# A change to a kernel

A Trainium2 kernel in raw Bass. Each change is traced through the code before it is run; then its result is given, and at the end why.

## The inputs

From the reference program:

~~~python
kernel_name = 'mk_gps_d1_gnn_r8_d37a01'
~~~

The reference program's inputs, by name, type and shape:

~~~text
x: float32 [6250, 256]
src: int32 [100000]
dst: int32 [100000]
L0_gnn_W_w: float32 [256, 256]
L0_gnn_W_b: float32 [256]
L0_gnn_a_w: float32 [512]
L0_gnn_a_b: float32 [1]
L0_mix_Wq: float32 [256, 256]
L0_mix_Wkv: float32 [512, 256]
L0_mix_Wproj: float32 [256, 256]
L0_mix_bproj: float32 [256]
L0_ffn_router_w: float32 [8, 256]
L0_ffn_w1: float32 [8, 256, 256]
L0_ffn_b1: float32 [8, 256]
L0_ffn_w2: float32 [8, 256, 256]
L0_ffn_b2: float32 [8, 256]
~~~

## The kernel

This version passes the check below. Parts that the changes do not touch are left out, as marked.

~~~python
from contextlib import ExitStack
import concourse.bass as bass
from concourse import mybir
F32 = mybir.dt.float32
I32 = mybir.dt.int32
U16 = mybir.dt.uint16
BF16 = mybir.dt.bfloat16
F16 = mybir.dt.float16
ALU = mybir.AluOpType
ACT = mybir.ActivationFunctionType
AX = mybir.AxisListType
P = 128
ds = bass.ds
def graph_layer(nc, x, src, dst, W_w, W_b, a_w, a_b, Wq, Wkv, Wproj, bproj, router_w, w1, b1, w2, b2, out):
    N, D = x.shape
    E = src.shape[0]
    X = router_w.shape[0]
    H = 8
    DH = D // H
# ... lines 20 to 25 left out
    assert EFULL == P - 1 and EREST > 0
# ... lines 27 to 37 left out
    for a, z in COLS:
        BATCH.append(BATCH[-1] + (z - a) // NC)
# ... lines 40 to 51 left out
    assert QT * P * CH + P < 32768 and BC // 2 <= P and BC % 2 == 0
    assert TT <= 256 and N <= 7 * 1024 and CW * W <= 512
    U7 = max(u for u in range(1, 8) if W % u == 0)
    TW = D + 2
# ... lines 56 to 62 left out
    with ExitStack() as ctx:
# ... lines 64 to 70 left out
        def part(*shape):
# ... lines 72 to 75 left out
            assert place[0] <= W * TW
# ... lines 77 to 94 left out
        assert free + 6 * NB * P <= 2 * W * P
# ... lines 96 to 99 left out
        x_rows = [big[:, free + n * 2 * (D + 1):free + (n + 1) * 2 * (D + 1)].rearrange("p (j c) -> p j c", j=2)
                  for n in range(2)]
        assert X * D <= 4 * PE_ * D and free + 4 * (D + 1) <= 2 * W * P
# ... lines 103 to 107 left out
        wwx = sb("wwx", [P, 2, TW])
        wkvT = sb("wkvT", [P, 2, 2 * D])
# ... lines 110 to 114 left out
        ident = sb("ident", [P, P])
        onesf = sb("onesf", [P, P])
        before = sb("before", [P, P])
# ... lines 118 to 132 left out
        for k in (TT, P, P, P):
            hots.append([])
            for _ in range(2):
                hots[-1].append(big[:, free:free + k * NC // 2].bitcast(F16).rearrange("p (i r u) -> p i r u", i=NC // 2, u=2))
                free += k * NC // 2
        assert free <= 2 * W * P
# ... lines 139 to 147 left out
        assert T % 2 == 0
# ... lines 149 to 192 left out
        def piece(*shape, dt=F32, of=None):
            n = 1
            for k in shape:
                n *= k
            size = n if dt in (F32, I32) else -(-n // 2)
            a, at[0] = at[0], at[0] + size
            assert at[0] <= SCR
            v = scr[:, a:a + size]
            if dt is not F32:
                v = v.bitcast(dt)[:, 0:n]
            if len(shape) > 1:
                names = [f"d{k}" for k in range(len(shape))]
                v = v.rearrange(f"p ({' '.join(names)}) -> p {' '.join(names)}", **dict(zip(names, shape)))
            return v
        def pairs(a, n, of=None):
            if of is None:
# ... lines 209 to 214 left out
        assert TG * P <= T + T // 2 and TG <= 8 and TT <= 4 * NG
        HC = BC // 2
        srank, si, ai, bi = piece(BC), piece(BC, dt=I32), piece(BC, dt=I32), piece(BC, dt=I32)
        th, ph = piece(BC, dt=F16), piece(BC, dt=F16)
        colt = piece(2, W, dt=F16)[0:HC]
        vi, vhi, vlo = (piece(BC, dt=I32)[0:W] for _ in range(3))
        vh, vl = (piece(BC, dt=F16)[0:W] for _ in range(2))
        lbd, lbc = piece(W)[0:W], piece(1)[0:W]
        chunks = piece(W, dt=I32)
        chunkf, total, delta = piece(W), piece(W), piece(W)
        steps_ = piece(W + 1)
        adst, asrc, wbb, bpb, prod = piece(D), piece(D), piece(TW), piece(D), piece(D)
# ... lines 227 to 229 left out
        xn = [piece(D + 1) for _ in range(XR)]
        TR = 4
# ... lines 232 to 234 left out
        assert TR * TW + XR * D <= 10 * D
# ... lines 236 to 239 left out
        assert NBL * TT <= T
        node = piece(T, dt=I32)
        startw, stw, inw = (tiles[0:64, T + T // 2 + TT + n * NG:T + T // 2 + TT + (n + 1) * NG] for n in range(3))
        assert TT + 3 * NG <= 4 * NG + 2
        at[0] = 0
        Shi = [piece(NC // 2, P, 2, dt=F16) for _ in range(2)]
        Slo = [piece(NC // 2, P, 2, dt=F16) for _ in range(2)]
        U = piece(D + 1)
        extra = at[0]
        x_cols = [piece(2, 2 * P) for _ in range(2)]
        ev, rv = piece(2, 2 * P), piece(2, 2 * P)
# ... lines 251 to 257 stand in the diff
        place[0] = 0
        G = part(GR, GT, TW)
        Gh = work[:, 0:GR * GT * TW].bitcast(F16).rearrange("p (r j c) -> p r j c", r=GR, j=GT)
        def tiled(n=1):
            return part(n * NC * P // 2).bitcast(F16)
        hot = [tiled().rearrange("p (i r u) -> p i r u", i=NC // 2, u=2) for _ in range(2)]
        V = tiled().rearrange("p (i r u) -> p i r u", i=NC // 2, u=2)
        OT = tiled().rearrange("p (j e) -> p j e", j=ST)
        hh = part(D)
        extra = place[0]
        mm_ = part(2, D)
        qd = part(2, 2 * P)
# ... lines 270 to 280 stand in the diff
        mloc = sb("mloc", [P, GS])
        mx = sb("mx", [P, 2, GS + 1])
        cc = sb("cc", [P, GS])
        dR = sb("dR", [P, 2, GS])
        gg = sb("gg", [P, 4, GS])
        s1 = sb("s1", [P, ST])
        s2 = sb("s2", [P, ST])
        s3 = sb("s3", [P, ST])
# ... lines 289 to 299 left out
        bank = [ctx.enter_context(nc.psum_tensor(f"bank{n}", [P, 512], F32)) for n in range(8)]
        loaded = {n: sem("loaded_" + n) for n in ("edges", "neighbours", "x", "raw", "weights", "experts0", "experts1", "b2", "list")}
# ... lines 302 to 307 left out
        (s_hot, s_col, s_colsb, s_base, s_v, s_rank, s_max, s_b, s_a, s_a1, s_a2, s_perm, s_rec, s_dest,
         s_turned, s_list) = (sem("s_" + k) for k in (
             "hot", "col", "colsb", "base", "v", "rank", "max", "b", "a", "a1", "a2", "perm", "rec", "dest",
             "turned", "list"))
# ... lines 312 to 315 left out
        (n_xn, n_xt, n_xnT, n_wh, n_fd, n_hi, n_less, n_lo, n_bias, n_sum, n_mean, n_var, n_ones) = (
            sem("n_" + k) for k in ("xn", "xt", "xnT", "wh", "fd", "hi", "less", "lo", "bias", "sum", "mean", "var",
# ... lines 318 to 326 left out
        (k_ps, k_raw, k_kk, k_sum, g_sb, g_ps, g_T, c_psum, c_mask, c_ksum, c_mps, c_m) = (
            sem(k) for k in ("k_ps", "k_raw", "k_kk", "k_sum", "g_sb", "g_ps", "g_T", "c_psum", "c_mask", "c_ksum",
                             "c_mps", "c_m"))
        a_q, a_raw, a_qT, a_den, a_rec, a_rt, a_rsb, a_ex, a_qd, a_pj, a_x = (
            sem("a_" + k) for k in ("q", "raw", "qT", "den", "rec", "rt", "rsb", "ex", "qd", "pj", "x"))
# ... lines 332 to 343 left out
        assert NG <= 512
        NB0 = 10
        NODE_AT = {NB0 + w * (BATCH[-1] - 1 - NB0) // (W - 1): w for w in range(W)}
        assert len(NODE_AT) == W and max(NODE_AT) < BATCH[-1]
        BASES_AT = 4
        assert BATCH[1] > NB0 > BASES_AT
        VT = bank[0][:, :].bitcast(F16)
        def spread_of(s):
            return bank[2][:, 0:2 * ST].rearrange("p (j c) -> p j c", c=2)
        PW = -(-W // 2)
        of_pair = [min(2, W - 2 * p) for p in range(PW)]
        EARLY, FIRST_EARLY = 6, 3
# ... lines 356 to 362 stand in the diff
            return 7 if p % 2 == 0 else (4 if p < EARLY else 1)
        NBAT = -(-W // NB)
        of_batch = [min(NB, W - NB * b) for b in range(NBAT)]
        F_AT, at_ = [], max(A_AT) + 9
        for b in range(NBAT):
            whole = -(-(NB * b + of_batch[b]) * NG // (W - 1)) if b + 1 < NBAT else NG
# ... lines 369 to 374 stand in the diff
        S_END = max(ADD_AT) + 1
        FIRST = {F_AT[b]: b for b in range(NBAT)}
        def slot(b, e):
            return b * X + e
        def halves(b):
            return [(j, min(2, of_batch[b] - j)) for j in range(0, of_batch[b], 2)]
        HALF0 = [0]
        for b in range(NBAT):
            HALF0.append(HALF0[-1] + X * len(halves(b)))
        def half_index(b, e, h):
            return HALF0[b] + e * len(halves(b)) + h
        Y_BANK = (7, 1)
# ... lines 387 to 392 left out
        def _(sp):
            a = FROM
            for n, (arr, buf) in enumerate(((src, srci), (dst, dsti))):
# ... lines 396 to 410 left out
            sp.dma_start(wwx[:, :, 0:D], W_w.rearrange("(h p) c -> p h c", p=P)).then_inc(loaded["weights"], 16)
# ... lines 412 to 440 left out
            def turned_rows(load, p):
                for j in range(of_pair[p]):
# ... lines 443 to 446 left out
            def node_rows(p):
                for j in range(of_pair[p]):
                    w = 2 * p + j
                    sp.dma_start(x_rows[p % 2][:, j, :], normed_rows[w * P:(w + 1) * P, :]
# ... lines 451 to 463 left out
            sp.dma_start(listed_t[:, 0:full, :, :].rearrange("p g e c -> p g (e c)"),
                         binned[0:full * P * (P // CH), :].rearrange("(g p k) c -> p g (k c)", p=P, k=P // CH)
                         ).then_inc(loaded["list"], 16)
            if T % P:
                sp.dma_start(listed_t[0:T % P, full, :, :].rearrange("p e c -> p (e c)"),
                             binned[full * P * (P // CH):DUMP, :].rearrange("(p k) c -> p (k c)", k=P // CH)
                             ).then_inc(loaded["list"], 16)
# ... lines 471 to 473 left out
            for s in range(-1, NS):
# ... lines 475 to 487 left out
                    if n > 1:
                        sp.wait_ge(w_hi, n - 1)
                        sp.wait_ge(w_lo, n - 1)
                    sp.dma_start(stages[n % 2], wn[e:e + PE_].rearrange("e (h p) f -> p e h f", p=P)
                                 ).then_inc(loaded[f"experts{n % 2}"], 16)
                if s == B2_AT:
                    sp.wait_ge(w_hi, 2 * PIECES)
                    sp.wait_ge(w_lo, 2 * PIECES)
# ... lines 496 to 503 stand in the diff
                    turned_rows(PW + p, p)
            wid = sp.alloc_register("wid_out")
            for b in range(NBAT):
                sp.wait_ge(m_add, half_index(b, X - 1, len(halves(b)) - 1) + 1)
                for j in range(of_batch[b]):
                    r = b * NB + j
                    if r < W - 1:
                        sp.reg_load(wid, wids[0:1, r:r + 1])
# ... lines 512 to 515 left out
            for i in range(2):
                sp.wait_ge(m_out[i], 16 * sum(of_batch[i::2]))
        @block.gpsimd
        def _(pool):
# ... lines 520 to 532 left out
            pool.memset(ident[:, :], 0.0).then_inc(masks, 1)
# ... lines 534 to 541 left out
            pool.affine_select(out=ident[:, :], in_=ident[:, :], compare_op=ALU.not_equal, fill=1.0, base=0,
# ... lines 543 to 550 left out
            for b, (a, z) in enumerate(COLS):
                n = (z - a) // 2
                pool.wait_ge(s_v, b + 1)
                if b:
                    pool.wait_ge(s_max, -(-(COLS[b - 1][1] - COLS[b - 1][0]) // CW) + sum(
                        -(-(zz - aa) // CW) for aa, zz in COLS[:b - 1]))
                for k, of in enumerate((vh, vl)):
                    pool.dma_start(vrow[k:k + 1, 0:2 * n * W].rearrange("a (w c) -> a w c", w=W),
                                   of[:, 0:2 * n]).then_inc(s_row[b % 2], 16)
# ... lines 560 to 580 left out
        def _(act):
            for n, o in enumerate((wqT[:, :, 0:P], wqT[:, :, P:D], wkvT[:, :, 0:P], wkvT[:, :, P:2 * P],
                                   wkvT[:, :, 2 * P:3 * P], wkvT[:, :, 3 * P:4 * P], wpT[:, :, 0:P],
                                   wpT[:, :, P:D])):
                act.wait_ge(wt_ps, n + 1)
                act.copy(o, bank[n][:, 0:D].rearrange("p (h c) -> p h c", h=2)).then_inc(wt_sb, 1)
            act.wait_ge(wt_ps, 9)
            act.copy(rwT[:, :, :], bank[0][:, 0:2 * X].rearrange("p (h c) -> p h c", h=2)).then_inc(wt_sb, 1)
            act.copy(b1c[:, :, :], bank[0][:, 2 * X:4 * X].rearrange("p (h e) -> p h e", h=2)).then_inc(wt_sb, 1)
            act.wait_ge(consts, CONSTS)
            act.activation(lessh[:, :], ident[:, :], ACT.Copy, scale=-1.0).then_inc(n_ones, 1)
# ... lines 592 to 608 left out
            def normed(i):
# ... lines 610 to 613 left out
                if i < XR:
                    act.copy(xn[r][:, D:D + 1], valid[:, 0:1])
                if i == W - 1:
                    act.copy(xn[r][:, D:D + 1], valid[:, i:i + 1])
                act.activation(xn[r][:, 0:D], xs[:, i, :], ACT.Identity, bias=nb[:, i:i + 1], scale=rs[:, i:i + 1]
                               ).then_inc(n_xn, 1)
            def turned_norm(i):
# ... lines 621 to 624 left out
                act.copy(xnT[i % XR], bank[3][:, 0:D].rearrange("p (h c) -> p h c", h=2)).then_inc(n_xnT, 1)
            def node_row(i):
                act.wait_ge(n_wh, i + 1)
                of, q = bank[6 + i % 2], i % TR
                if i >= TR:
                    act.wait_ge(table_out[q], 16 * (i // TR))
                else:
                    act.copy(tabh[q][:, D:D + 1], valid[:, 0:1])
                    act.activation(tabh[q][:, D + 1:D + 2], valid[:, 0:1], ACT.Copy, scale=0.0)
                act.copy(tabh[q][:, 0:D], of[:, 0:D]).then_inc(n_hi, 1)
                act.activation(tab[q][:, D + 1:D + 2], of[:, D:D + 1], ACT.Copy, scale=valid[:, i:i + 1])
                act.copy(fdc[:, i:i + 1], of[:, D:D + 1])
                act.copy(frc[:, i:i + 1], of[:, D + 1:D + 2]).then_inc(n_fd, 1)
            def rest_row(i):
                act.wait_ge(n_less, i + 1)
                act.copy(tabh[i % TR][:, D + 2:2 * D + 2], bank[6 + i % 2][:, 0:D]).then_inc(n_lo, 1)
# ... lines 641 to 644 left out
            for b in range(NBL):
# ... lines 646 to 656 left out
                for k in range(2):
                    ins = act.copy(recs[:, b, :, k], bank[4 + k][:, 0:TT])
                ins.then_inc(s_rec, 1)
            rest_row(W - 1)
            act.activation(started[:, 5:6], epsc[:, :], ACT.Exp)
            def keys_raw(p):
                n = of_pair[p] * D
# ... lines 664 to 667 left out
                act.activation(e_, bank[key_bank(p)][:, 0:n], ACT.Exp)
                act.activation(r_, bank[key_bank(p)][:, 0:n], ACT.Relu).then_inc(k_raw, 1)
# ... lines 670 to 678 left out
            def exps(s):
# ... lines 680 to 682 left out
                act.activation(w4[:, :], s3[:, :], ACT.Exp)
                act.activation(w4h[:, :], s3[:, :], ACT.Exp).then_inc(e_w4, 1)
# ... lines 685 to 696 left out
            def change(s):
                act.wait_ge(e_dR, s + 1)
                if s > 3:
                    act.wait_ge(e_U, GS * (s - 3))
                for k in range(GS):
                    g = GS * s + k
                    ins = act.activation(gg[:, s % 4, k:k + 1], dR[:, s % 2, k:k + 1], ACT.Exp, bias=cut[:, g:g + 1])
                ins.then_inc(e_gg, 1)
# ... lines 705 to 723 stand in the diff
                act.activation(sdb[:, 0:n], mvb[:, 0:n, 1], ACT.Sqrt, bias=epsc[:, :]).then_inc(m_sd, 1)
            wid = act.alloc_register("wid_norm")
            def norms(b, h):
                act.wait_ge(m_rs, b + 1)
                if b and h == 0:
                    act.wait_ge(m_xt, 2 * b if b < NBAT else 0)
                if b > 1 and h == 0:
                    act.wait_ge(m_out[b % 2], 16 * sum(of_batch[b % 2:b:2]))
# ... lines 732 to 740 left out
            def norm_hi(b, h):
                j, n = halves(b)[h]
                act.wait_ge(m_xt, sum(len(halves(k)) for k in range(b)) + h + 1)
                if b > 1 and h == 0:
                    act.wait_ge(m_up, slot(b - 1, 0))
                act.copy(x2p[b % 2][0][:, :, j * P:(j + n) * P],
                         bank[2][:, :].rearrange("p (h n) -> p h n", h=2)[:, :, 0:n * P]).then_inc(m_xhi, 1)
            def softmax(b):
                n = of_batch[b]
                act.wait_ge(m_diff, b + 1)
                act.activation(ex[:, 0:n, :], lg[:, 0:n, :], ACT.Exp).then_inc(m_ex, 1)
# ... lines 752 to 759 left out
            def hidden_hi(b, e):
# ... lines 761 to 764 left out
                act.copy(hTp[0][:, k % 2, :, 0:n * P], hT[:, :, 0:n * P]).then_inc(m_hi, 1)
            def weights_hi(n):
                act.wait_ge(loaded[f"experts{n % 2}"], 16 * (n // 2 + 1))
                e = n % PIECES * PE_
                act.copy(wparts[n // PIECES * 2][:, e:e + PE_, :, :], stages[n % 2]).then_inc(w_hi, 1)
            for s in range(-2, S_END):
# ... lines 771 to 786 left out
                if s + 2 < NS:
                    one_hot_turned(s + 2)
                    if s in UP_AT:
                        act.activation(ready[:, s:s + 1], epsc[:, :], ACT.Exp)
                if s - 2 in A_AT:
                    reciprocals_sb(A_AT[s - 2])
                for p in K_AT.get(s, ()):
                    keys_raw(p)
                if s == CTX_AT + 2:
                    act.wait_ge(g_ps, 1)
                    act.copy(GsT, bank[7][:, :].rearrange("p (c d) -> p c d", c=2)).then_inc(g_T, 1)
# ... lines 798 to 805 stand in the diff
                    norms(FIRST[s + 3], 0)
                if s + 2 in FIRST and of_batch[FIRST[s + 2]] > 2:
                    norms(FIRST[s + 2], 1)
        @block.tensor
        def _(pe):
            pe.wait_ge(consts, CONSTS)
            pe.wait_ge(loaded["raw"], 16 * 5)
            for n in range(8):
                for h in range(2):
                    mm = pe.transpose(bank[n][:, h * P:(h + 1) * P], wraw[:, n, h * P:(h + 1) * P], ident[:, :])
                mm.then_inc(wt_ps, 1)
            pe.wait_ge(wt_sb, 1)
            for h in range(2):
                pe.transpose(bank[0][:, h * X:(h + 1) * X], rws[:, h * P:(h + 1) * P], ident[0:X, 0:X])
                mm = pe.transpose(bank[0][:, (2 + h) * X:(3 + h) * X], b1r[:, h * P:(h + 1) * P], ident[0:X, 0:X])
# ... lines 821 to 865 left out
            def permuted(b):
                if b:
                    pe.wait_ge(s_rec, b)
                for n in range(BATCH[b], BATCH[b + 1]):
# ... lines 870 to 874 left out
                    for j in range(NC):
                        for k, A in enumerate((A1, A2)):
# ... lines 877 to 882 left out
            def turn_norm(i):
# ... lines 884 to 886 left out
                for h in range(2):
                    mm = pe.transpose(bank[3][:, h * P:(h + 1) * P], xn[i % XR][:, h * P:(h + 1) * P], ident[:, :])
                mm.then_inc(n_xt, 1)
            def table_row(i):
# ... lines 891 to 893 left out
                of = bank[6 + i % 2][:, 0:TW]
                pe.matmul(of, onesq[:, :], brow[:, :], start=True, stop=False)
                for h in range(2):
                    mm = pe.matmul(of, xnT[i % XR][:, h, :], wwx[:, h, :], start=False, stop=(h == 1))
# ... lines 898 to 921 left out
            pe.transpose(bank[6][0:1, 0:P], cmax[:, :], ident[:, :]).then_inc(c_ps, 1)
            pe.wait_ge(c_in, 2)
            pe.matmul(bank[6][:, 0:1], onesf[0:1, :], c1[:, :], start=True, stop=True).then_inc(c_ps, 1)
            pe.transpose(bank[7][0:W, 0:P], frc[:, :], ident[:, :]).then_inc(c_ps, 1)
            def keys(p):
                pe.wait_ge(cols_in[p % 2], 16 * sum(of_pair[p % 2:p + 1:2]))
                if p > 1:
                    pe.wait_ge(k_raw, p - 1)
                for j in range(of_pair[p]):
                    for h in range(2):
                        mm = pe.matmul(bank[key_bank(p)][:, j * D:(j + 1) * D], x_cols[p % 2][:, h, j * P:(j + 1) * P],
                                       wkvT[:, h, 0:D], start=(h == 0), stop=(h == 1))
                mm.then_inc(k_ps, 1)
            def key_sums(p):
                pe.wait_ge(k_kk, p + 1)
                pe.wait_ge(x_rows_in[p % 2], 16 * sum(of_pair[p % 2:p + 1:2]))
                for j in range(of_pair[p]):
                    for h in range(2):
                        mm = pe.matmul(bank[5 + h][:, 0:D + 1], kk[p % 2][:, j, h * P:(h + 1) * P], x_rows[p % 2][:, j, :],
                                       start=(p + j == 0), stop=(p == PW - 1), skip_group_check=True)
# ... lines 942 to 948 left out
            pe.wait_ge(loaded["list"], 16 * LISTS)
# ... lines 950 to 974 left out
            def spread(s):
                if s - 2 + 2 in FIRST or s - 2 + 1 in FIRST:
                    b = FIRST[s] if s in FIRST else FIRST[s - 1]
                    pe.wait_ge(m_xlo, sum(len(halves(k)) for k in range(b + 1)) - (s in FIRST and of_batch[b] > 2)
# ... lines 979 to 985 left out
                for j in range(ST):
                    g = GS * s + j // GT
                    of = spread_of(s)[:, j, :]
                    pe.matmul(of, OT[:, j, :], prA[:, g + 1, :], start=True, stop=False)
                    mm = pe.matmul(of, OT[:, j, :], prB[:, g + 1, :], start=False, stop=True)
                mm.then_inc(e_EX, 1)
            def total(g):
# ... lines 993 to 996 left out
                of = bank[3 + g % 2]
                for j in range(GT):
                    n = g % GS * GT + j
                    hi, lo = (S[s % 2][:, n // 2, :, n % 2] for S in (Shi, Slo))
                    pe.matmul(of[:, 0:D + 1], hi, Gh[:, r, j, 0:D + 1], start=(j == 0), stop=False)
                    pe.matmul(of[:, 0:D], hi, Gh[:, r, j, D + 2:2 * D + 2], start=False, stop=False)
                    mm = pe.matmul(of[:, 0:D + 1], lo, Gh[:, r, j, 0:D + 1], start=False, stop=(j == GT - 1))
                mm.then_inc(e_A, 1)
            def contexts(n):
                if n == 1:
                    pe.wait_ge(g_sb, 1)
                    pe.wait_ge(k_raw, PW)
                    for c in range(2):
                        for h in range(2):
                            mm = pe.transpose(bank[7][:, c * D + h * P:c * D + (h + 1) * P],
                                              Gs[:, h, c * P:(c + 1) * P], ident[:, :])
                    mm.then_inc(g_ps, 1)
                if n == 3:
                    pe.wait_ge(g_T, 1)
                    for h in range(2):
                        for c in range(2):
                            mm = pe.matmul(bank[5][:, h * P:(h + 1) * P], wkvT[:, c, D + h * P:D + (h + 1) * P],
                                           GsT[:, c, h * P:(h + 1) * P], start=(c == 0), stop=(c == 1))
                    mm.then_inc(c_psum, 1)
# ... lines 1021 to 1024 left out
                    mm.then_inc(c_mps, 1)
            def queries(p):
                load, n = PW + p, of_pair[p] * P
                mine = [of_pair[k % PW] for k in range(load + 1) if k % 2 == load % 2]
                pe.wait_ge(cols_in[load % 2], 16 * sum(mine))
                if p:
                    pe.wait_ge(a_raw, p)
                for o in range(2):
                    for h in range(2):
# ... lines 1034 to 1074 stand in the diff
                pe.wait_ge(m_x2, NB * b + j + n)
                pe.wait_ge(e_s3, scored(u))
                done = sum(len(halves(k)) for k in range(b)) + h
                if done:
                    pe.wait_ge(m_xlo, done)
                if b and h == 0:
                    pe.wait_ge(m_lcopy, b)
                for i in range(n):
                    for c in range(2):
                        mm = pe.transpose(bank[2][:, c * D + i * P:c * D + (i + 1) * P],
                                          x2[:, j + i, c * P:(c + 1) * P], ident[:, :])
                mm.then_inc(m_xt, 1)
            PAIRS = ((0, 0), (0, 1), (1, 0))
            def logits(b, u):
                pe.wait_ge(m_xlo, sum(len(halves(k)) for k in range(b + 1)))
                pe.wait_ge(e_s3, scored(u))
                for j in range(of_batch[b]):
                    for h in range(2):
                        for m, (pw, px) in enumerate(PAIRS):
# ... lines 1094 to 1096 left out
            def up(b, e):
                k, n = slot(b, e), of_batch[b]
                pe.wait_ge(m_xlo, sum(len(halves(i)) for i in range(b + 1)))
                if k:
                    pe.wait_ge(m_g, 2 * k)
                for f in range(2):
                    for h in range(2):
                        for m, (pw, px) in enumerate(PAIRS):
# ... lines 1105 to 1108 left out
            def down(b, e, h):
# ... lines 1110 to 1114 left out
                for c in range(n):
                    of = bank[Y_BANK[i % 2]][:, c * D:(c + 1) * D]
                    pe.matmul(of, onesq[:, :], b2p[:, e * D:(e + 1) * D], start=True, stop=False)
                    for f in range(2):
                        for m, (ph, pw) in enumerate(PAIRS):
                            mm = pe.matmul(of, hTp[ph][:, k % 2, f, (j + c) * P:(j + c + 1) * P], w2p[pw][:, e, f, :],
                                           start=False, stop=(f == 1 and m == 2))
                mm.then_inc(m_y, 1)
            pe.wait_ge(indexed, 1)
            for s in range(-2, S_END):
                if s == F_AT[0]:
                    pe.wait_ge(b_parts, 1)
                if 0 <= s < NS:
                    for g in range(GS * s, GS * s + GS // 2):
                        total(g)
# ... lines 1130 to 1136 stand in the diff
                    norm_turned(FIRST[s + 2], 0, s)
                if s + 1 in FIRST:
                    norm_turned(FIRST[s + 1], len(halves(FIRST[s + 1])) - 1, s)
                if s in FIRST:
                    logits(FIRST[s], s)
                if s in UP_AT:
# ... lines 1143 to 1151 stand in the diff
                    spread(s + 2)
                if s in DOWN_AT and len(halves(DOWN_AT[s][0])) > 1:
                    down(*DOWN_AT[s], 1)
                for p in K_AT.get(s, ())[1:]:
                    keys(p)
                for p in K_AT.get(s - 1, ()):
                    key_sums(p)
# ... lines 1159 to 1168 stand in the diff
            def link(ins):
                steps[0] += 1
                ins.then_inc(dv, 1)
                dve.wait_ge(dv, steps[0])
            def pause():
                dve.memset(idle[:, :], 0.0)
            def rest(n):
                dve.memset(rested[:, n:n + 1], 0.0)
            dve.memset(srci[FROM:P, EREST:EC], (W + 1) * P).then_inc(padded, 1)
# ... lines 1178 to 1182 left out
            assert 8 * ECP <= W * BC
# ... lines 1184 to 1188 left out
            def one_hots(b, first=0, end=W):
                a, z = COLS[b]
                if b > 1 and first == 0:
                    dve.wait_ge(s_max, sum(-(-(zz - aa) // CW) for aa, zz in COLS[:b - 1]))
# ... lines 1193 to 1198 left out
            dve.scalar_tensor_tensor(ranks[:, :], ident[:, :], 32768.0, before[:, :], ALU.mult, ALU.add)
            dve.tensor_copy(ladder[:, :], before[:, :])
            dve.tensor_copy(identh[:, :], ident[:, :])
# ... lines 1202 to 1206 left out
            link(dve.scalar_tensor_tensor(v2f, i3, 256.0, i2, ALU.mult, ALU.add))
# ... lines 1208 to 1213 left out
            def bases(b):
# ... lines 1215 to 1221 left out
                link(dve.tensor_tensor_scan(lb[:, b, 1:W + 1], onesf[:, 0:W], chunkf, 0.0, ALU.mult, ALU.add))
                link(dve.memset(lb[:, b, 0:1], 0.0))
                link(dve.scalar_tensor_tensor(lbd, lb[0:W, b, 0:W], float(CH), ident[0:W, 0:W], ALU.mult, ALU.mult))
# ... lines 1225 to 1235 left out
            for n, a in enumerate((adst, asrc)):
                for h in range(2):
                    link(dve.tensor_tensor(prod, wwx[:, h, 0:D], a, ALU.mult))
                    link(dve.tensor_reduce(wwx[:, h, D + n:D + n + 1], prod, AX.X, ALU.add))
                link(dve.tensor_tensor(prod, wbb[:, 0:D], a, ALU.mult))
                link(dve.tensor_reduce(wbb[:, D + n:D + n + 1], prod, AX.X, ALU.add))
            for parts, of in ((brow[:, :], wbb), (bprow[:, :], bpb)):
                link(dve.memset(parts, 0.0))
                link(dve.tensor_copy(parts[0:1, :], of[0:1, :]))
                link(dve.tensor_copy(parts[32:33, :], of[32:33, :]))
                last = dve.tensor_tensor(parts[32:33, :], of[32:33, :], parts[32:33, :], ALU.subtract)
# ... lines 1247 to 1254 left out
            def dests_of(b):
# ... lines 1256 to 1260 left out
                link(dve.tensor_scalar(steps_[:, W:W + 1], delta[:, W - 1:W], -1.0, float(DUMP + b * QT * P),
                                       ALU.mult, ALU.add))
# ... lines 1263 to 1265 left out
                link(dve.tensor_tensor(cmp, cmp, steps_.rearrange("p (a w) -> p a w", a=1).to_broadcast([P, QT, W + 1]),
                                       ALU.mult))
# ... lines 1268 to 1277 left out
            def tile_order():
                dve.wait_ge(prefix, 1)
                link(dve.tensor_copy(ntc[0:W, :], bank[2][0:W, 0:1]))
                link(dve.scalar_tensor_tensor(keyc[0:W, :], ident[0:W, W - 1:W], 4096.0, ntc[0:W, :], ALU.mult, ALU.add))
                link(dve.tensor_scalar(order[0:W, :], keyf[0:W, :], keyc[0:W, :], None, ALU.is_equal))
                link(dve.tensor_tensor(order[0:W, :], order[0:W, :], before[0:W, 0:W], ALU.mult))
# ... lines 1284 to 1286 left out
                link(dve.tensor_tensor(less[0:W, :], less[0:W, :], ntf[0:W, :], ALU.mult))
# ... lines 1288 to 1290 left out
                dve.tensor_scalar(less[0:W, :], ident[0:W, 0:W], tsc[0:W, :], None, ALU.mult).then_inc(ntc_done, 1)
            def tile_bases():
                dve.wait_ge(prefix, 2)
                link(dve.tensor_scalar(base[:, :], bank[2][:, 64:64 + W], float(GC), None, ALU.mult))
# ... lines 1295 to 1298 left out
            def tile_starts():
                link(dve.tensor_scalar(stw[0:W, :], inw[0:W, :], tsc[0:W, :], None, ALU.is_ge))
                link(dve.scalar_tensor_tensor(stw[0:W, :], inw[0:W, :], tec[0:W, :], stw[0:W, :], ALU.is_lt, ALU.mult))
# ... lines 1302 to 1304 left out
            for b, (a, z) in enumerate(COLS):
                chunks_b = range(0, z - a, CW)
                for k_, c in enumerate(chunks_b):
# ... lines 1308 to 1333 left out
                link(dve.scalar_tensor_tensor(th[:, 0:m], si[:, 0:m], float(CH), bi[:, 0:m], ALU.mult, ALU.add))
                for n in range(BATCH[b], BATCH[b + 1]):
# ... lines 1336 to 1340 left out
                    if n == NB0 - 1:
                        dve.wait_ge(std_done, 1)
                        link(dve.reciprocal(rs[:, :], sd[:, :]))
                        dve.tensor_tensor(nb[:, :], nb[:, :], rs[:, :], ALU.mult).then_inc(rstd_done, 1)
# ... lines 1345 to 1351 left out
                    dve.tensor_tensor(A1[n % 2], Ah[n % 2], pairs(v1h[:, c:c + NC], P, 1), ALU.mult
                                      ).then_inc(s_a1, 1)
                    dve.tensor_tensor(A2[n % 2], Ah[n % 2], pairs(v2h[:, c:c + NC], P, 1), ALU.mult
# ... lines 1355 to 1364 left out
            def keys_one(p):
                n = of_pair[p]
# ... lines 1367 to 1379 left out
            link(dve.scalar_tensor_tensor(col, col, 1024.0, one, ALU.mult, ALU.add))
            link(dve.tensor_scalar(row16, node, -1.0, None, ALU.add))
            link(dve.tensor_scalar(node, node, 1, float(W * P - 1), ALU.is_lt, ALU.mult))
# ... lines 1383 to 1386 left out
            link(dve.tensor_copy(eh.rearrange("p (h f) -> p h f", h=H),
                                 ident[0:H, 0:H].rearrange("p (h a) -> p h a", a=1).to_broadcast([H, H, DH])))
# ... lines 1389 to 1400 left out
            def edge_scores(s):
# ... lines 1402 to 1407 left out
                dve.scalar_tensor_tensor(s2[:, :], s1[:, :], ALPHA, s1[:, :], ALU.mult, ALU.max).then_inc(e_s2, 1)
# ... lines 1409 to 1415 left out
            def weights(s):
# ... lines 1417 to 1420 left out
                dve.tensor_tensor(Shi[s % 2], hot[s % 2], pairs(w4h[:, :], P, 1), ALU.mult)
                dve.wait_ge(e_w4l, s + 1)
                dve.tensor_tensor(Slo[s % 2], hot[s % 2], pairs(w4l[:, :], P, 1), ALU.mult).then_inc(e_S, 1)
            def values(s):
# ... lines 1425 to 1428 left out
                dve.tensor_tensor(V, hot[s % 2], pairs(fdp[:, s % 2, :], P, 1), ALU.mult).then_inc(e_V, 1)
            def shifts(s):
# ... lines 1431 to 1441 left out
                dve.scalar_tensor_tensor(prA[:, g + 1:g + GS + 1, 1], cc[:, :], ALPHA, cc[:, :], ALU.mult, ALU.max
# ... lines 1443 to 1448 left out
            def add_up(g):
# ... lines 1450 to 1453 left out
                dve.scalar_tensor_tensor(U, U, gg[:, g // GS % 4, g % GS:g % GS + 1], bank[3 + g % 2][:, 0:D + 1],
                                         ALU.mult, ALU.add).then_inc(e_U, 1)
            def window_end(g):
                with dve.If(dve.snap(last_group) == g + 1):
# ... lines 1458 to 1465 left out
                    dve.reciprocal(rd[:, :], dn[:, :]).then_inc(f_rd, 1)
                    dve.wait_ge(f_rd, w + 1)
                    dve.tensor_scalar(hh, U[:, 0:D], rd[:, :], 0.0, ALU.mult, ALU.max).then_inc(f_hh, 1)
                    dve.wait_ge(f_hh, w + 1)
                    x_w = xs[:, ds(dve.snap(wid, min_val=0, max_val=W - 1), 1), :].rearrange("p a c -> p (a c)")
                    dve.tensor_tensor(x_w, x_w, hh, ALU.add).then_inc(f_x, 1)
                    dve.reg_add(window, window, 1)
            def windows_added():
                dve.wait_ge(f_x, dve.snap(window, min_val=0, max_val=W) + 1)
# ... lines 1475 to 1488 stand in the diff
                    for h in range(2):
                        last = dve.tensor_copy(Gs[:, h, :], bank[5 + h][:, 0:D + 1])
                    last.then_inc(g_sb, 1)
                    dve.wait_ge(g_sb, 1)
                    link(dve.memset(sums_k, 0.0))
                    for h in range(2):
                        n_ = H // 2
                        last = dve.tensor_scalar(sums_k[:, h, h * n_:(h + 1) * n_],
                                                 heads.rearrange("p (i f) -> p i f", i=n_)[:, :, 0],
                                                 Gs[:, h, D:D + 1], None, ALU.mult)
                    last.then_inc(c_ksum, 1)
                if n == 3:
                    dve.wait_ge(c_psum, 1)
                    for h in range(2):
                        last = dve.tensor_tensor(ctxT[:, h, :], bank[5][:, h * P:(h + 1) * P], heads[:, :], ALU.mult)
                    last.then_inc(c_mask, 1)
# ... lines 1505 to 1514 stand in the diff
                windows_added()
                dve.wait_ge(a_pj, p + 1)
                dve.tensor_tensor(x_p, x_p, bank[7][:, 0:n * D].rearrange("p (j c) -> p j c", j=n), ALU.add
                                  ).then_inc(a_x, 1)
                dve.wait_ge(a_x, p + 1)
            def norm_stats(b):
                n = of_batch[b]
                windows_added()
# ... lines 1523 to 1534 left out
            def norm_scales(b):
# ... lines 1536 to 1539 left out
                link(dve.reciprocal(rsb[:, 0, 0:n], sdb[:, 0:n]))
                dve.tensor_scalar(rsb[:, 1, 0:n], rsb[:, 0, 0:n], 1.0, None, ALU.add)
                link(dve.scalar_tensor_tensor(rsb[:, 2, 0:n], mvb[:, 0:n, 0], -1.0, rsb[:, 0, 0:n], ALU.mult, ALU.mult))
                dve.memset(started[:, 0:1], 0.0).then_inc(m_rs, 1)
            def norm_lo(b, h):
                j, n = halves(b)[h]
                dve.wait_ge(m_xhi, sum(len(halves(k)) for k in range(b)) + h + 1)
# ... lines 1547 to 1555 left out
            def route(b):
# ... lines 1557 to 1566 left out
                link(dve.tensor_tensor(o1, o1, keys, ALU.mult))
                link(dve.tensor_reduce(k_, o1, AX.X, ALU.max))
                link(dve.tensor_tensor(o1, keys, wide(k_), ALU.is_equal))
                link(dve.scalar_tensor_tensor(s_, o1, -3e38, l_, ALU.mult, ALU.add))
                link(dve.tensor_reduce(t_, s_, AX.X, ALU.max))
                link(dve.tensor_tensor(o2, s_, wide(t_), ALU.is_equal))
                link(dve.tensor_tensor(o2, o2, keys, ALU.mult))
# ... lines 1574 to 1576 left out
            def combine(b):
# ... lines 1578 to 1583 left out
                link(dve.reciprocal(r_, t_))
                link(dve.tensor_tensor(s_, e_, wide(r_), ALU.mult))
                link(dve.tensor_tensor(s_, s_, o1, ALU.mult))
                link(dve.tensor_reduce(t_, s_, AX.X, ALU.add))
                link(dve.tensor_scalar(t_, t_, 1e-12, None, ALU.max))
                link(dve.reciprocal(r_, t_))
                dve.tensor_tensor(comb[:, b % 2, 0:n, :], s_, wide(r_), ALU.mult).then_inc(m_comb, 1)
# ... lines 1591 to 1596 left out
            def add(b, e, h):
# ... lines 1598 to 1604 left out
                for c in range(n):
                    a_ = acc[b % 2][:, j + c, :]
                    ins = dve.scalar_tensor_tensor(a_, bank[Y_BANK[i % 2]][:, c * D:(c + 1) * D], comb[:, b % 2, j + c, e:e + 1],
                                                   a_, ALU.mult, ALU.add)
# ... lines 1609 to 1614 left out
            for s in range(-2, S_END):
                if 0 <= s + 1 < NS:
                    edge_scores(s + 1)
                if s + 2 < NS:
                    one_hots_of(s + 2)
                if 0 <= s + 1 < NS:
                    weights(s + 1)
                if s + 2 < NS:
                    values(s + 2)
                if 0 <= s < NS:
# ... lines 1625 to 1634 stand in the diff
                    norm_lo(FIRST[s + 2], 0)
                if s + 1 in FIRST:
                    norm_lo(FIRST[s + 1], len(halves(FIRST[s + 1])) - 1)
                if s in FIRST:
                    logits_copied(FIRST[s])
                if s + 2 < NS:
                    shifts(s + 2)
                if s in ADD_AT and len(halves(ADD_AT[s][0])) > 1:
# ... lines 1643 to 1656 stand in the diff
                    norm_stats(FIRST[s + 5])
                if s + 4 in FIRST:
                    norm_scales(FIRST[s + 4])
                if s in FIRST:
                    route(FIRST[s])
                if s in UP_AT:
                    split(*UP_AT[s])
                if s - 2 in P_AT:
                    weights_lo(P_AT[s - 2])
                contexts(s - CTX_AT)
                if s == B2_AT + 1:
# ... lines 1668 to 1674 left out
def kernel(**inputs):
# ... lines 1676 to 1681 left out
    for name in _INS:
        a = _np.ascontiguousarray(inputs[name])
        arrays[f"in_{name}_dram"] = a
        args.append(nc.dram_tensor(f"in_{name}_dram", a.shape, _mybir.dt.from_np(a.dtype), kind="ExternalInput").ap())
    shape = inputs['x'].shape
    args.append(nc.dram_tensor("out_dram", shape, _mybir.dt.float32, kind="ExternalOutput").ap())
    graph_layer(nc, *args)
    return _run(nc, [arrays], core_ids=[0]).results[0]["out_dram"]
~~~

## The check

Each version is built for the chip and then run in the instruction-level simulator with its race detector on. The run must end, and the outputs must be finite and agree with the reference within bounds. A version can fail by a data race, a semaphore race, a deadlock, NaN or inf, wrong values, a read of memory that it has not written, or a refusal by the build. The simulator fills memory that was never written with NaN and refuses most reads of bytes that still belong to an earlier tile. The race detector takes semaphore waits and drains, with what follows from them, as order. Queue order serves between TensorE's matmuls and transposes, except in the row-tile case below; on another engine it does not order a compute instruction's write after an earlier compute instruction's read, whatever the distance. It also counts as data races, when nothing orders them, two engines on one PSUM bank and 32-partition quadrant, reads included; two matmuls from different row tiles of one tiling mode into one bank and quadrant; and two Pool instructions in which different Q7 cores both read or both write the same 16 partitions, the cores being counted from each operand's start partition. A wait on an engine's compute instruction covers its earlier compute instructions. Most reads of SBUF or PSUM bytes last written under another tensor's name are refused, padding included.

## Change 1, to the kernel above

~~~diff
--- before.py
+++ after.py
@@ -251,7 +251,7 @@
         q_ = [piece(2, 2 * P) for _ in range(2)]
         eh = piece(2 * P)[0:H]
         sums_k = piece(2, H)
-        rec = piece(2 * H)
+        rec = piece(4 * H)
         at[0] = extra
         x2p = [[piece(2, NB * P, dt=F16) for _ in range(2)] for _ in range(2)]
         x2 = piece(NB, D)
@@ -270,11 +270,17 @@
         Gs = part(2, D + 1)
         GsT = part(2, D)
         ctxT = qd[:, :, 0:P]
+        ev, rv, qd, q_ = [ev], [rv], [qd], list(q_)
+        spare = wkvT.rearrange("p h c -> p (h c)")
+        for n, of in enumerate((ev, rv)):
+            of.append(spare[:, n * 2 * D:(n + 1) * 2 * D].rearrange("p (h n) -> p h n", h=2))
+        qd.append(wwx.rearrange("p h c -> p (h c)")[:, 0:2 * D].rearrange("p (h n) -> p h n", h=2))
+        q_ += [v.rearrange("p j c -> p (j c)")[:, 0:2 * D].rearrange("p (h n) -> p h n", h=2) for v in x_rows]
         KEYS_AT = 4 * 4 * D
         evs, rvs, kk = ([big[:, KEYS_AT + (2 * k + n) * 2 * D:KEYS_AT + (2 * k + n + 1) * 2 * D].rearrange(
             "p (j c) -> p j c", j=2) for n in range(2)] for k in range(3))
         assert KEYS_AT >= 10 * D and KEYS_AT + 12 * D <= 2 * WE
-        recT = Gs.rearrange("p h c -> p (h c)")[0:H, 0:2 * P]
+        recT = Gs.rearrange("p h c -> p (h c)")[0:H, 0:4 * P]
         place[0] = extra
         acc = [part(NB, D) for _ in range(2)]
         fdp = sb("fdp", [P, 2, ST], F16)
@@ -356,7 +362,10 @@
         K_AT = {s: range(EARLY + 2 * s + 2, min(EARLY + 2 * s + 4, PW)) for s in range(-1, -(-(PW - EARLY) // 2) - 1)}
         CTX_AT = max(K_AT) + 2
         A_FROM = CTX_AT + 4
-        A_AT = {A_FROM + p: p for p in range(PW)}
+        QW = -(-PW // 2)
+        A_AT = {A_FROM + u: u for u in range(QW)}
+        def pairs_of(u):
+            return range(2 * u, min(2 * u + 2, PW))
         P_AT = {CTX_AT + 1 + 2 * n: n for n in range(2 * PIECES)}
         B2_AT = max(P_AT) + 4
         def key_bank(p):
@@ -369,6 +378,7 @@
             at_ = max(at_, (min(whole, NG) - 1) // GS + 6)
             F_AT.append(at_)
             at_ += X
+        assert F_AT[0] > B2_AT + 1
         UP_AT = {F_AT[b] + e: (b, e) for b in range(NBAT) for e in range(X)}
         DOWN_AT = {t + 1: k for t, k in UP_AT.items()}
         ADD_AT = {t + 2: k for t, k in UP_AT.items()}
@@ -496,8 +506,7 @@
                     for n in (0, 32):
                         sp.dma_start(stageb[n:n + 1, :], b2.rearrange("(a e) d -> a (e d)", a=1)
                                      ).then_inc(loaded["b2"], 16)
-                if s + 1 in A_AT:
-                    p = A_AT[s + 1]
+                for p in pairs_of(A_AT[s + 1]) if s + 1 in A_AT else ():
                     sp.wait_ge(k_ps, PW)
                     if p > 1:
                         sp.wait_ge(a_q, p - 1)
@@ -705,19 +714,20 @@
             def queries_raw(p):
                 n = of_pair[p] * P
                 act.wait_ge(a_q, p + 1)
-                if p:
-                    act.wait_ge(a_qT, p)
+                if p > 1:
+                    act.wait_ge(a_qT, p - 1)
                 else:
                     act.wait_ge(k_kk, PW)
+                    act.wait_ge(c_psum, 1)
                 of = bank[5][:, :].rearrange("p (h n) -> p h n", h=2)[:, :, 0:n]
-                act.activation(ev[:, :, 0:n], of, ACT.Exp)
-                act.activation(rv[:, :, 0:n], of, ACT.Relu).then_inc(a_raw, 1)
-            def reciprocals_sb(p):
-                n = of_pair[p] * P
-                act.wait_ge(a_rt, p + 1)
-                if p:
-                    act.wait_ge(a_ex, p)
-                act.copy(recT[:, 0:n], bank[1][0:H, P:P + n]).then_inc(a_rsb, 1)
+                act.activation(ev[p % 2][:, :, 0:n], of, ACT.Exp)
+                act.activation(rv[p % 2][:, :, 0:n], of, ACT.Relu).then_inc(a_raw, 1)
+            def reciprocals_sb(u):
+                act.wait_ge(a_rt, u + 1)
+                if u:
+                    act.wait_ge(a_ex, 2 * u)
+                n = sum(of_pair[p] for p in pairs_of(u)) * P
+                act.copy(recT[:, 0:n], bank[1][0:H, 0:n]).then_inc(a_rsb, 1)
             def norm_scale(b):
                 n = of_batch[b]
                 act.wait_ge(m_ag, NB * b + n)
@@ -798,8 +808,8 @@
                 if s == CTX_AT + 5:
                     act.wait_ge(c_mps, 1)
                     act.copy(mm_, bank[6][:, :].rearrange("p (h o) -> p h o", h=2)).then_inc(c_m, 1)
-                if s in A_AT:
-                    queries_raw(A_AT[s])
+                for p in pairs_of(A_AT[s]) if s in A_AT else ():
+                    queries_raw(p)
                 if s - 1 in P_AT:
                     weights_hi(P_AT[s - 1])
                 if s + 3 in FIRST:
@@ -1034,41 +1044,48 @@
                         mm = pe.matmul(bank[5][:, o * D:o * D + n], wqT[:, h, o * P:(o + 1) * P],
                                        x_cols[load % 2][:, h, 0:n], start=(h == 0), stop=(h == 1))
                 mm.then_inc(a_q, 1)
-            def denominators(p):
-                pe.wait_ge(a_qT, p + 1)
+            def denominators(u):
+                pe.wait_ge(a_qT, pairs_of(u)[-1] + 1)
                 pe.wait_ge(c_ksum, 1)
-                if p:
-                    pe.wait_ge(a_rsb, p)
-                for j in range(of_pair[p]):
-                    for h in range(2):
-                        mm = pe.matmul(bank[1][:, j * H:(j + 1) * H], q_[p % 2][:, h, j * P:(j + 1) * P],
-                                       sums_k[:, h, :], start=(h == 0), stop=(h == 1))
+                if u:
+                    pe.wait_ge(a_rec, u)
+                    pe.wait_ge(a_x, pairs_of(u - 1)[0])
+                for p in pairs_of(u):
+                    for j in range(of_pair[p]):
+                        at_ = (p % 2 * 2 + j) * H
+                        for h in range(2):
+                            mm = pe.matmul(bank[7][:, at_:at_ + H], q_[p % 4][:, h, j * P:(j + 1) * P],
+                                           sums_k[:, h, :], start=(h == 0), stop=(h == 1))
                 mm.then_inc(a_den, 1)
-            def reciprocals_turned(p):
-                pe.wait_ge(a_rec, p + 1)
-                for j in range(of_pair[p]):
-                    mm = pe.transpose(bank[1][0:H, (1 + j) * P:(2 + j) * P], rec[:, j * H:(j + 1) * H], ident[:, :])
+            def reciprocals_turned(u):
+                pe.wait_ge(a_rec, u + 1)
+                if u:
+                    pe.wait_ge(a_rsb, u)
+                for j in range(sum(of_pair[p] for p in pairs_of(u))):
+                    mm = pe.transpose(bank[1][0:H, j * P:(j + 1) * P], rec[:, j * H:(j + 1) * H], ident[:, :])
                 mm.then_inc(a_rt, 1)
             def expanded(p):
                 n = of_pair[p] * P
-                pe.wait_ge(a_rsb, p + 1)
+                pe.wait_ge(a_rsb, p // 2 + 1)
                 if p:
                     pe.wait_ge(a_qd, p)
                 else:
                     pe.wait_ge(c_m, 1)
                 for h in range(2):
-                    mm = pe.matmul(bank[6][:, h * D:h * D + n], eh[:, h * P:(h + 1) * P], recT[:, 0:n],
-                                   start=True, stop=True)
+                    mm = pe.matmul(bank[6][:, h * D:h * D + n], eh[:, h * P:(h + 1) * P],
+                                   recT[:, p % 2 * 2 * P:p % 2 * 2 * P + n], start=True, stop=True)
                 mm.then_inc(a_ex, 1)
             def projected(p):
                 pe.wait_ge(a_qd, p + 1)
                 if p:
                     pe.wait_ge(a_x, p)
+                if p // 2 + 1 < QW:
+                    pe.wait_ge(a_rec, p // 2 + 2)
                 for j in range(of_pair[p]):
                     of = bank[7][:, j * D:(j + 1) * D]
                     pe.matmul(of, onesq[:, :], bprow[:, :], start=True, stop=False)
                     for h in range(2):
-                        mm = pe.matmul(of, qd[:, h, j * P:(j + 1) * P], mm_[:, h, :], start=False, stop=(h == 1))
+                        mm = pe.matmul(of, qd[p % 2][:, h, j * P:(j + 1) * P], mm_[:, h, :], start=False, stop=(h == 1))
                 mm.then_inc(a_pj, 1)
             def norm_turned(b, h, u):
                 j, n = halves(b)[h]
@@ -1130,7 +1147,7 @@
                 for p in K_AT.get(s, ())[0:1]:
                     keys(p)
                 if s - 3 in A_AT:
-                    expanded(A_AT[s - 3])
+                    expanded(2 * A_AT[s - 3])
                 if s - 2 in A_AT:
                     denominators(A_AT[s - 2])
                 if s + 2 in FIRST and of_batch[FIRST[s + 2]] > 2:
@@ -1143,9 +1160,13 @@
                     up(*UP_AT[s])
                 if s + 2 < NS:
                     turn(s + 2)
+                for p in pairs_of(A_AT[s])[0:1] if s in A_AT else ():
+                    queries(p)
                 if 0 <= s < NS:
                     for g in range(GS * s + GS // 2, GS * (s + 1)):
                         total(g)
+                for p in pairs_of(A_AT[s - 3])[1:] if s - 3 in A_AT else ():
+                    expanded(p)
                 if s in DOWN_AT:
                     down(*DOWN_AT[s], 0)
                 if s + 2 < NS:
@@ -1159,10 +1180,12 @@
                 contexts(s - CTX_AT)
                 if s - 2 in A_AT:
                     reciprocals_turned(A_AT[s - 2])
-                if s in A_AT:
-                    queries(A_AT[s])
                 if s - 3 in A_AT:
-                    projected(A_AT[s - 3])
+                    projected(2 * A_AT[s - 3])
+                for p in pairs_of(A_AT[s])[1:] if s in A_AT else ():
+                    queries(p)
+                for p in pairs_of(A_AT[s - 3])[1:] if s - 3 in A_AT else ():
+                    projected(p)
         @block.vector
         def _(dve):
             steps = [0]
@@ -1475,14 +1498,14 @@
             def queries_one(p):
                 n = of_pair[p] * P
                 dve.wait_ge(a_raw, p + 1)
-                if p > 1:
-                    dve.wait_ge(a_qd, p - 1)
-                dve.scalar_tensor_tensor(q_[p % 2][:, :, 0:n], ev[:, :, 0:n], 1.0, rv[:, :, 0:n], ALU.min, ALU.add
+                if p > 3:
+                    dve.wait_ge(a_qd, p - 3)
+                dve.scalar_tensor_tensor(q_[p % 4][:, :, 0:n], ev[p % 2][:, :, 0:n], 1.0, rv[p % 2][:, :, 0:n], ALU.min, ALU.add
                                          ).then_inc(a_qT, 1)
-            def reciprocals(p):
-                n = of_pair[p] * H
-                dve.wait_ge(a_den, p + 1)
-                dve.reciprocal(rec[:, 0:n], bank[1][:, 0:n]).then_inc(a_rec, 1)
+            def reciprocals(u):
+                n = sum(of_pair[p] for p in pairs_of(u)) * H
+                dve.wait_ge(a_den, u + 1)
+                dve.reciprocal(rec[:, 0:n], bank[7][:, 0:n]).then_inc(a_rec, 1)
             def contexts(n):
                 if n == 0:
                     dve.wait_ge(k_sum, PW)
@@ -1505,10 +1528,10 @@
             def divided(p):
                 n = of_pair[p] * P
                 dve.wait_ge(a_ex, p + 1)
-                if p:
-                    dve.wait_ge(a_pj, p)
+                if p > 1:
+                    dve.wait_ge(a_pj, p - 1)
                 of = bank[6][:, :].rearrange("p (h n) -> p h n", h=2)[:, :, 0:n]
-                dve.scalar_tensor_tensor(qd[:, :, 0:n], of, 1e6, q_[p % 2][:, :, 0:n], ALU.min, ALU.mult).then_inc(a_qd, 1)
+                dve.scalar_tensor_tensor(qd[p % 2][:, :, 0:n], of, 1e6, q_[p % 4][:, :, 0:n], ALU.min, ALU.mult).then_inc(a_qd, 1)
             def mixed(p):
                 n = of_pair[p]
                 x_p = xs[:, 2 * p:2 * p + n, :]
@@ -1625,10 +1648,14 @@
                     for g in range(GS * s, GS * s + GS // 2):
                         add_up(g)
                         window_end(g)
-                if s - 4 in A_AT:
-                    mixed(A_AT[s - 4])
+                for p in pairs_of(A_AT[s - 4])[1:] if s - 4 in A_AT else ():
+                    mixed(p)
+                if s - 2 in A_AT:
+                    reciprocals(A_AT[s - 2])
                 if s - 3 in A_AT:
-                    divided(A_AT[s - 3])
+                    divided(2 * A_AT[s - 3])
+                for p in pairs_of(A_AT[s - 1])[0:1] if s - 1 in A_AT else ():
+                    queries_one(p)
                 if s in ADD_AT:
                     add(*ADD_AT[s], 0)
                 if s + 2 in FIRST and of_batch[FIRST[s + 2]] > 2:
@@ -1643,14 +1670,16 @@
                     add(*ADD_AT[s], 1)
                 for p in K_AT.get(s - 1, ()):
                     keys_one(p)
-                if s - 2 in A_AT:
-                    reciprocals(A_AT[s - 2])
-                if s - 1 in A_AT:
-                    queries_one(A_AT[s - 1])
+                for p in pairs_of(A_AT[s - 3])[1:] if s - 3 in A_AT else ():
+                    divided(p)
+                for p in pairs_of(A_AT[s - 1])[1:] if s - 1 in A_AT else ():
+                    queries_one(p)
                 if 0 <= s < NS:
                     for g in range(GS * s + GS // 2, GS * (s + 1)):
                         add_up(g)
                         window_end(g)
+                if s - 3 in A_AT:
+                    mixed(2 * A_AT[s - 3])
                 if s - 1 in FIRST:
                     combine(FIRST[s - 1])
                 if s + 5 in FIRST:
~~~

### Trace

**Step 1, the diff in order.**
- `rec` grows from 2H to 4H.
- `ev`, `rv`, `qd` become two-deep and `q_` four-deep. The new members are views of `wkvT`, `wwx` and `x_rows`.
- `recT` widens from 2P to 4P columns of `Gs`.
- `A_AT` holds QW two-pair steps. An assert on `F_AT[0]` is added.
- SP loads two pairs a step.
- ACT `queries_raw` and `reciprocals_sb` get new waits on `a_qT`, `c_psum` and `a_ex`.
- PE `denominators` moves from bank 1 to bank 7. The turned reciprocals take bank 1, columns 0 to 4P. `projected` adds a wait on `a_rec`.
- The PE loop moves the first `queries` ahead of the second-half totals.
- DVE `queries_one`, `reciprocals` and `divided` are re-indexed. The DVE loop moves `reciprocals` and the first `divided`/`queries_one` early, and the even `mixed` to the end.

**Step 2, shapes.** The code's views require D = 2P (`ev` is `(2, 2 * P)` and the spare slice is 2D split by h=2), so P=128, D=256. `wkvT` has 4D=1024 columns: `ev[1]` takes 0..511 and `rv[1]` 512..1023. `wwx` has 2(D+2)=516 columns and `qd[1]` takes 512. `x_rows[n]` has 514 and `q_` takes 512. `Gs` has 514 and `recT` takes 512. Bank 1 takes 4P=512 fp32, exactly one bank. `rec` grows by 16 words in a piece area that still asserts its end. The shapes fit.

**Step 3, who last reads the borrowed bytes?** `wkvT` is read by `keys` and by contexts n==3, which ends in `c_psum`. For p=0 and p=1 `queries_raw` waits `act.wait_ge(c_psum, 1)`, and that covers PE's earlier `keys`. `wwx` is read by `table_row`; `divided(1)` waits `a_ex` 2, a later PE instruction. `x_rows` is read by `key_sums`; `queries_one(2)` waits `a_raw` 3, which follows `a_q` 3, again later on PE. The views keep the parent tensors' names, and each is written over 0:n before it is read over 0:n.

They start at `free` in `big`, next to the unseen placement of the expert stages (lines 96 to 99). The stage DMAs run from about `CTX_AT+1`, while `q_[2]` is live up to max(A_AT)+2. Where `stages` lies is left out, so no finding rests on it. It remains a risk.

**Step 5, bank 5 at the first query.** contexts(3) on DVE reads bank 5 (`ctxT`, `c_mask`) at s=CTX_AT+3. `queries(0)` runs at CTX_AT+4 and now precedes `contexts(4)` on PE. Is the write to bank 5 still after the DVE read? `queries(0)` waits only `cols_in`. Before it, PE issues `turn(s + 2)`, which consumes V made by `values(s + 2)` on DVE in iteration CTX_AT+4. That follows contexts(3) on DVE, so its completion covers that read. The wait inside `turn` is left out, but V reaches PE through `e_V`. No race is shown.

**Step 6, ring counts.**
- `ev[p%2]`: last reader `queries_one(p-2)`, count p-1; the wait is `a_qT, p - 1`. For p=2 that is 1.
- `q_[p%4]`: p=4 waits `a_qd` 1, which is `divided(0)`. PE's `denominators(0)` is covered by `a_den` 1, waited for by `reciprocals(0)` earlier on DVE.
- `qd[p%2]`: `divided(p)` waits `a_pj` p-1, which is `projected(p-2)`.
- `recT`: `reciprocals_sb(u)` waits `a_ex` 2u, so both expansions of u-1 are done. For u=0 the chain `a_rt`, `a_rec` comes after the DVE reads of `Gs`.
- `rec`: `reciprocals(u)` waits `a_den` u+1. PE issued `reciprocals_turned(u-1)` before that.
- bank 5: `queries(p)` waits `a_raw` p. bank 6: `expanded(p)` waits `a_qd` p.
Every count agrees with its user.

**Step 7, banks 7 and 1.** At step s let v be the unit with s-3=A_v. PE runs `denominators(v+1)`, then `projected(2v)`, then `projected(2v+1)`. The first waits `a_rec` v+1 and `a_x` 2v, so `mixed(2v-1)` has left bank 7. `projected(2v)` waits `a_rec` v+2, so the denominators are read, and `a_x` 2v. `projected(2v+1)` waits `a_x` 2v+1. The last unit skips the `a_rec` wait only where no further denominators exist. Each denominator group closes both h matmuls before the next start clears the bank's bits, and the PSUM page of the Trainium skill makes clearing harmful only to open groups. Bank 1 is written after `a_rsb` u, and is now read by ACT only.

**Step 8, deadlock within one iteration.** DVE `mixed(2v-1)` needs `a_pj` 2v, from PE iteration s-1. `denominators(v+1)` then proceeds, followed by `reciprocals(v+1)`. `divided(2v)` needs `expanded(2v)`, which needs `a_rsb` v+1 from ACT iteration s-1. `queries_one(2v+4)` needs `a_raw` 2v+5, from ACT iteration s-1, and `a_qd` 2v+1, just made.

`divided(2v+1)` needs `expanded(2v+1)`, which PE issues after the second-half totals. DVE issues it before the second-half `add_up`. The totals alternate `bank[3 + g % 2]`, so with halves of at most two groups they need only first-half `add_up`. `VT` holds 1024 fp16 columns of bank 0, eight 128-wide tiles, which points to ST=8; with GT of at least 2 a half has at most two. GS itself is unseen.

`queries(2v+7)` needs `queries_raw(2v+6)`, which sits after `reciprocals_sb(v+1)` on ACT. That one needs `reciprocals_turned(v+1)`, issued earlier on PE. `mixed(2v)` at the end needs `projected(2v)`, whose waits were met above. `projected(2v+1)` ends PE's iteration after it. The first trips drop waits, or wait in their place for `k_kk`, `c_psum` and `c_m`, which come from earlier steps, and an odd last unit uses `pairs_of(u)[-1]`.

**Step 9, SP.** At iteration A-1 the second load waits `a_q` 2u, which is `queries(2u-1)` at the end of PE iteration A-1. Its own rows came an SP iteration earlier, so no loop closes. `x_cols` parity is kept by load PW+p, with the two loads on separate `cols_in` semaphores.

**Step 10, the tail.** `F_AT[0]` is at least max(A_AT)+9. `norm_stats` at F-5 is max(A_AT)+4; the odd `mixed` comes earlier in that DVE iteration. `acc`, `x2` and bank 7 in `down` come later, behind DVE and ACT waits. The new assert guards the PE wait on `b_parts`; its numbers depend on W, which is unseen, and a long run of pairs satisfies it.

**Step 11, forecast.** No printed line gives a fault. The riskiest new access is `queries(0)` into bank 5, closed by `turn(s + 2)` ahead of it; next is `q_` on `x_rows`, whose neighbours are unseen. Smaller doubts are GS and the assert. A pass is expected.

Verdict before the run: it passes the check (chance of passing: 67 in 100).

### Result

The version passed the check. It also gave the right result on a Trainium2 chip.

## Why change 1 passed

A near version deadlocked:

~~~text
DeadlockException: Deadlock detected!
simulate(): machine quiescent with 9 timeline(s) still parked — deadlock:
  Core 0: DVE waits for an instruction of its own.
  The program has branches, so an instruction said to be still to come may never run.
  Core 0: DVE is stuck at I-30345 (TensorScalarPtr, kernel.py:1503): a_qd (Sem199) is 1 and must be >= 2. DVE I-30347 (TensorScalarPtr, kernel.py:1534) would add 1, but comes 1 instruction after this wait, on the same engine; 23 more instructions would add to it.
[cut]
~~~

From that version to this one:

~~~diff
--- before.py
+++ after.py
@@ -1671,8 +1671,8 @@
                 for p in K_AT.get(s - 1, ()):
                     keys_one(p)
+                for p in pairs_of(A_AT[s - 3])[1:] if s - 3 in A_AT else ():
+                    divided(p)
                 for p in pairs_of(A_AT[s - 1])[1:] if s - 1 in A_AT else ():
                     queries_one(p)
-                for p in pairs_of(A_AT[s - 3])[1:] if s - 3 in A_AT else ():
-                    divided(p)
                 if 0 <= s < NS:
                     for g in range(GS * s + GS // 2, GS * (s + 1)):
~~~

The riskiest place is the DVE order inside one step. `queries_one(p)` reuses `q_[p % 4]`, so it waits `dve.wait_ge(a_qd, p - 3)`, and `a_qd` is incremented only by `divided`, on the same engine. In the step where `A_AT[s - 3]` is v, the odd query is pair 2v+5. It needs `a_qd` at 2v+2, which is reached by `divided(2v+1)`, the odd division of that very step. This version issues `for p in pairs_of(A_AT[s - 3])[1:]` with `divided(p)` before the loop that issues the odd `queries_one(p)`, so the count exists in time. The even query 2v+4 needs 2v+1, made by `divided(2 * A_AT[s - 3])` just ahead of it.

The near version swaps only the two odd loops. With v=0, `queries_one(5)` needs 2 while only `divided(0)` has run. The message says exactly that: `a_qd` "is 1 and must be >= 2", and I-30347 "would add 1, but comes 1 instruction after this wait, on the same engine". That I-30345 is `queries_one(5)` is inferred from the counts.

The rule comes from the code and the message: an engine cannot pass a wait whose increment it issues only later. The strict FIFO queue that the PSUM page gives VectorE agrees. The passing version also ran correctly on the chip; the near version on a chip is not run.

The trace in hindsight. The forecast was right. Step 8 came closest to the deciding order, but closed only the even query: "`queries_one(2v+4)` needs `a_raw` 2v+5 ... and `a_qd` 2v+1, just made." The odd query 2v+5, which needs `a_qd` 2v+2 from `divided(2v+1)`, was never set against the loop order, and that is where the near version stops. No step that the forecast rests on is false; step 1 lists the first `divided` among the calls moved early, but the diff leaves it in the place where the single `divided` stood. Steps 4, 5, 8 and 10 leaned on left-out lines: the place of `stages`, the wait inside `turn`, the sizes GS and ST, and W in the assert. The pass settles the `F_AT[0]` assert and shows no fault on the other three for the tested shapes.

To carry over. When a ring is deepened and its work regrouped into several items per step, check for each item, the last in the group included, that any increment its reuse wait needs from the same engine is issued earlier in that engine's own order.
